# A change to a kernel

A Trainium2 kernel in raw Bass. Each change is traced through the code before it is run; then its result is given, and at the end why.

## The inputs

The reference program's inputs, by name, type and shape:

~~~text
x: float32 [8, 128, 128]
cond_1024: float32 [8, 128]
ctx_1024: float32 [8, 120, 128]
L0_xcond_w_ada: float32 [128, 1152]
L0_xcond_b_ada: float32 [1152]
L0_xcond_w_qkv: float32 [128, 384]
L0_xcond_b_qkv: float32 [384]
L0_xcond_w_so: float32 [128, 128]
L0_xcond_b_so: float32 [128]
L0_xcond_w_q: float32 [128, 128]
L0_xcond_b_q: float32 [128]
L0_xcond_w_kv: float32 [128, 256]
L0_xcond_b_kv: float32 [256]
L0_xcond_w_co: float32 [128, 128]
L0_xcond_b_co: float32 [128]
L0_xcond_w_m1: float32 [128, 1024]
L0_xcond_b_m1: float32 [1024]
L0_xcond_w_m2: float32 [512, 128]
L0_xcond_b_m2: float32 [128]
L1_xcond_W_mod: float32 [128, 768]
L1_xcond_b_mod: float32 [768]
L1_xcond_W_qkv: float32 [128, 384]
L1_xcond_b_qkv: float32 [384]
L1_xcond_W_proj: float32 [128, 128]
L1_xcond_b_proj: float32 [128]
L1_xcond_W_qc: float32 [128, 128]
L1_xcond_b_qc: float32 [128]
L1_xcond_W_kvc: float32 [128, 256]
L1_xcond_b_kvc: float32 [256]
L1_xcond_W_cproj: float32 [128, 128]
L1_xcond_b_cproj: float32 [128]
L1_xcond_W_mlp1: float32 [128, 512]
L1_xcond_b_mlp1: float32 [512]
L1_xcond_W_mlp2: float32 [512, 128]
L1_xcond_b_mlp2: float32 [128]
L2_xcond_Wq: float32 [128, 128]
L2_xcond_bq: float32 [128]
L2_xcond_Wkv: float32 [128, 256]
L2_xcond_bkv: float32 [256]
L2_xcond_Wp: float32 [128, 128]
L2_xcond_bp: float32 [128]
L2_xcond_Wss_q: float32 [128, 256]
L2_xcond_bss_q: float32 [256]
L2_xcond_Wss_kv: float32 [128, 256]
L2_xcond_bss_kv: float32 [256]
L3_xcond_ln1_w: float32 [256, 128]
L3_xcond_ln1_b: float32 [256]
L3_xcond_ln2_w: float32 [256, 128]
L3_xcond_ln2_b: float32 [256]
L3_xcond_ln3_w: float32 [256, 128]
L3_xcond_ln3_b: float32 [256]
L3_xcond_qkv_w: float32 [384, 128]
L3_xcond_sa_out_w: float32 [128, 128]
L3_xcond_q_w: float32 [128, 128]
L3_xcond_k_w: float32 [128, 128]
L3_xcond_v_w: float32 [128, 128]
L3_xcond_ca_out_w: float32 [128, 128]
L3_xcond_ffn_w1: float32 [512, 128]
L3_xcond_ffn_b1: float32 [512]
L3_xcond_ffn_w2: float32 [128, 512]
L3_xcond_ffn_b2: float32 [128]
~~~

## The kernel

This version passes the check below. Parts that the changes do not touch are left out, as marked.

~~~python
from contextlib import ExitStack
import numpy as np
import concourse.bass as bass
from concourse import mybir
F32 = mybir.dt.float32
BF16 = mybir.dt.bfloat16
ALU = mybir.AluOpType
ACT = mybir.ActivationFunctionType
AX = mybir.AxisListType.X
B, L, C, LC = 8, 128, 128, 120
H = 16
D = C // H
G = 4
J = H // G
SHIFT = 32
# ... lines 16 to 21 stand in the diff
NMOD = len(MODS)
NVEC = 2 * NMOD + GATED
class Blk:
    def __init__(self, kind, name, mod=None, eps=1e-6, windows=1, ctx=None, rope=False, bias=True, gate=None, act=None):
        self.kind, self.name, self.mod, self.eps, self.windows = kind, name, mod, eps, windows
        self.ctx, self.rope, self.bias, self.gate, self.act = ctx, rope, bias, gate, act
        self.attn = kind != "mlp"
        self.keys = LC if ctx is not None else L
BLOCKS = [
    Blk("soft", "sa0", mod=0, windows=2, gate=0),
    Blk("topk", "xa0", mod=1, ctx=0, gate=1),
    Blk("mlp", "ml0", mod=2, gate=2, act=ACT.Silu),
    Blk("soft", "sa1", mod=3, gate=3),
    Blk("soft", "xa1", ctx=1),
# ... lines 36 to 41 left out
NBLK = len(BLOCKS)
BIASED = [n for n, k in enumerate(BLOCKS) if k.bias and k.attn]
# ... lines 44 to 55 left out
for _k in BLOCKS:
    for _w, _n in ((("q", 1), ("k", 1), ("v", 1), ("o", 1)) if _k.attn
                   else (("b1", CH * (2 if _k.act == ACT.Silu else 1)), ("b2", 1))):
        if _k.bias:
# ... lines 60 to 68 stand in the diff
        def sem(name):
            return ctx.enter_context(nc.semaphore(name))
        def sems(name, n=G):
            return [sem(f"{name}{i}") for i in range(n)]
        bank_a = [ctx.enter_context(nc.psum_tensor(f"bank_a{i}", [128, 512], F32)) for i in range(2)]
        bank_b = [ctx.enter_context(nc.psum_tensor(f"bank_b{i}", [128, 512], F32)) for i in range(2)]
        bank_o = ctx.enter_context(nc.psum_tensor("bank_o", [128, 512], F32))
        bank_p = ctx.enter_context(nc.psum_tensor("bank_p", [128, 512], F32))
        bank_f = ctx.enter_context(nc.psum_tensor("bank_f", [128, 512], F32))
# ... lines 78 to 81 left out
        c_sb = sb("c_sb", [128, CTOT])
# ... lines 83 to 86 left out
        mods = sb("mods", [128, NVEC * B])
        bprime = sb("bprime", [128, NBLK])
        gbias = sb("gbias", [128, GATED * B])
# ... lines 90 to 96 left out
        half_neg = sb("half_neg", [128, 2 * B])
        ident = c_sb[:, 0:128]
# ... lines 99 to 106 stand in the diff
        rstd = sb("rstd", [128, 2])
        xn = [sb(f"xn{i}", [128, C]) for i in range(2)]
        ht = [sb(f"ht{i}", [128, L]) for i in range(2)]
        cslot = [sb(f"cslot{i}", [128, LC]) for i in range(2)]
# ... lines 111 to 120 stand in the diff
        mres = sb("mres", [128, H])
        mparts = sb("mparts", [128, 3 * H], BF16)
        mt = sb("mt", [128, L], BF16)
        pt = [sb(f"pt{i}", [128, 512]) for i in range(2)]
        ot = sb("ot", [128, 2 * L])
        rec = sb("rec", [128, H])
# ... lines 127 to 136 left out
        x_in, w_in, small_in, wmod_in, ctx_in = sem("x_in"), sems("w_in", 5), sem("small_in"), sem("wmod_in"), sem("ctx_in")
        silu_c, consts_made, pads_zero, pads_made = sem("silu_c"), sem("consts_made"), sem("pads_zero"), sem("pads_made")
        mods_mm, mods_add, mods_made, bp_mm, bp_made = (
            sem("mods_mm"), sem("mods_add"), sem("mods_made"), sem("bp_mm"), sem("bp_made"))
        gb_made = sem("gb_made")
        c_stat, c_aggr, c_eps, c_rstd, c_norm, c_tr, c_out = (
# ... lines 143 to 151 stand in the diff
        t8_done, tmr_done, t16_done, s3_done, mask_done, p_done = (
            sems("t8_done"), sems("tmr_done"), sems("t16_done"), sems("s3_done"), sems("mask_done"), sems("p_done"))
        b_done, pt_done, pv_done = sems("b_done"), sems("pt_done"), sems("pv_done", G - 1)
        o_done, o_free = sem("o_done"), sem("o_free")
        otn_done, rec_done, on_done, ont_done, ontc_done = (
            sem("otn_done"), sem("rec_done"), sem("on_done"), sem("ont_done"), sem("ontc_done"))
        y_done, yt_done, yb_done, xadd_done = sem("y_done"), sem("yt_done"), sem("yb_done"), sem("xadd_done")
        act_done, hid_done = sem("act_done"), sem("hid_done")
        stored = sem("stored")
        def before(n, *kinds):
# ... lines 162 to 167 stand in the diff
            return before(n, "soft")
        def topk_(n):
# ... lines 170 to 176 left out
        class At:
            def __init__(self, eng, n, c, i=None, held=None):
                self.eng, self.n, self.c, self.i, self.held = eng, n, c, i, held
                self.k, self.u = BLOCKS[n], c % 2
            def value(self, scale, add):
                if self.i is None:
                    return scale * self.c + add
                key = (scale, scale * self.c + add)
                if key not in self.held:
                    self.held[key] = self.eng.snap(self.i * (2 * scale) + key[1])
                    self.eng.compute_val(self.held[key])
                return self.held[key]
            def span(self, width, at=0):
                return bass.ds(self.value(width, at), width)
# ... lines 191 to 202 stand in the diff
        def pipeline(eng, step):
# ... lines 204 to 220 stand in the diff
        def bcol(k, what, at=0):
            c = BCOL[k.name, what] + at
            return b_sb[:, c:c + 1]
        def heads4(ap, n):
            return ap.rearrange("p (j n) -> p j n", n=n)
# ... lines 226 to 231 left out
        def _(sp):
# ... lines 233 to 236 left out
            sp.dma_start(wmod_sb[:], wmod).then_inc(wmod_in, 16)
            sp.dma_start(ctx_sb[0][:], ctx_t).then_inc(ctx_in, 16)
            sp.dma_start(ctxn_sb[:].rearrange("p (b c) -> p b c", b=B), ctx_n.rearrange("b s c -> s b c")).then_inc(ctx_in, 16)
            lo = 0
# ... lines 241 to 248 stand in the diff
        @block.gpsimd
        def _(pool):
# ... lines 251 to 256 stand in the diff
                for t in vpad:
                    last = nc.gpsimd.memset(t[:].rearrange("p (g r) -> p g r", g=G)[:, :, 64 * j + 32 + j:64 * j + 33 + j], 1.0)
# ... lines 259 to 274 left out
            def rstd_of(a):
                u = a.u
                a.wait(aggr_done, all_(a.n), carry=(pads_made, 1))
                a.wait(xn_done, all_(a.n), 2, carry=(pads_made, 1))
                nc.gpsimd.tensor_scalar(vareps[:, u:u + 1], mv[:, 2 * u + 1:2 * u + 2], a.k.eps, None, ALU.add).then_inc(eps_done, 1)
                a.wait(eps_done, all_(a.n))
                nc.gpsimd.tensor_tensor(rstd[:, u:u + 1], vareps[:, u:u + 1], half_neg[:, 0:1], ALU.pow).then_inc(rstd_done, 1)
            def context_of(a):
                if a.k.ctx is None:
                    return
                if a.k.ctx and a.first:
                    pool.wait_ge(c_out, 10)
                if a.k.ctx == 0 and a.first:
# ... lines 288 to 308 stand in the diff
                for g in range(G):
                    cols = slice(g * J * LC, (g + 1) * J * LC)
                    a.wait(s3_done[g], topk_(a.n), carry=(pads_made, 1))
                    nc.gpsimd.tensor_scalar(s3[:, cols], s3[:, cols], TAKEN, None, ALU.is_le).then_inc(mask_done[g], 1)
                    a.wait(mask_done[g], topk_(a.n))
# ... lines 314 to 329 stand in the diff
        @block.scalar
        def _(sc):
            sc.dma_start(x_sb[0:L - SHIFT, :].rearrange("p (b c) -> p b c", b=B), x[:, SHIFT:L, :].rearrange("b t c -> t b c")).then_inc(x_in, 16)
            sc.dma_start(x_sb[L - SHIFT:L, :].rearrange("p (b c) -> p b c", b=B), x[:, 0:SHIFT, :].rearrange("b t c -> t b c")).then_inc(x_in, 16)
# ... lines 334 to 349 left out
            def modulate(a):
                a.wait(xnt_done, all_(a.n))
                a.wait(proj_done, all_(a.n), 2)
                if a.k.mod is None:
                    nc.scalar.activation(ht[a.u][:], bank_p[:, 0:L], ACT.Copy).then_inc(ht_done, 1)
# ... lines 355 to 371 stand in the diff
                    for j in range(J):
                        last = nc.scalar.activation(
                            dst[rows, :].rearrange("p (g r) -> p g r", g=G)[:, :, 72 * j:72 * j + D],
                            bank_m[rows, 128:256].rearrange("p (g j d) -> p g j d", g=G, j=J)[:, :, j, :], ACT.Copy)
                last.then_inc(v_done, 1)
# ... lines 377 to 429 left out
            def heads_out(a):
# ... lines 431 to 433 left out
                nc.scalar.activation(ont[:], bank_f[:, 0:L], ACT.Copy).then_inc(ontc_done, 1)
            def branch_out(a):
                if not a.k.attn:
# ... lines 437 to 456 stand in the diff
                if done is not None:
                    branch_out(done)
                if attn:
# ... lines 460 to 465 stand in the diff
            pipeline(sc, step)
        @block.vector
        def _(ve):
# ... lines 469 to 485 left out
            for e in range(2):
                for b in range(B):
                    last = nc.vector.tensor_scalar(
                        cnorm[:, (e * B + b) * C:(e * B + b + 1) * C], ctxn_sb[:, b * C:(b + 1) * C], cmv[:, 2 * b:2 * b + 1],
# ... lines 490 to 499 stand in the diff
                nc.vector.bn_aggr(mv[:, 2 * u:2 * u + 2], stat[:, 6 * u:6 * u + 6]).then_inc(aggr_done, 1)
            def normalise(a):
                u = a.u
                a.wait(rstd_done, all_(a.n))
                a.wait(xnt_done, all_(a.n), 2)
                nc.vector.tensor_scalar(xn[u][:], x_sb[:, a.span(C)], mv[:, 2 * u:2 * u + 1], rstd[:, u:u + 1],
                                        ALU.subtract, ALU.mult).then_inc(xn_done, 1)
            def rotate(a):
                if not (a.k.attn and a.k.rope):
                    return
# ... lines 510 to 516 stand in the diff
                last.then_inc(ropec_done, 1)
                for at, m, c, s in parts:
                    last = nc.vector.tensor_tensor(ropes[:, at:at + m], bank_p[:, 256 + at:256 + at + m], c_sb[:, CCOL[s]:CCOL[s] + m], ALU.mult)
# ... lines 520 to 527 stand in the diff
                a.wait(mparts_done, soft_(a.n), 1)
                nc.vector.tensor_reduce(nmax[:, g * J:(g + 1) * J], heads4(bank_a[g % 2][:, 0:J * n], n), AX, ALU.max,
                                        negate=True).then_inc(a_free[g], 1)
            def split(a):
                base = soft_(a.n)
# ... lines 533 to 566 left out
            def row_stage(a, g):
                if a.k.kind == "soft":
                    maximum(a, g)
                elif a.k.kind == "topk":
                    take_top(a, g)
            def divide(a):
                if not a.k.attn:
                    return
                a.wait(otn_done, attn_(a.n))
# ... lines 576 to 582 stand in the diff
            def add(a):
                a.wait(yb_done, all_(a.n))
                nc.vector.tensor_tensor(x_sb[:, a.span(C)], x_sb[:, a.span(C)], bank_f[:, 0:C], ALU.add).then_inc(xadd_done, 1)
            def hidden_gate(a):
# ... lines 587 to 590 left out
                for c in range(CH):
                    last = nc.vector.scalar_tensor_tensor(
# ... lines 593 to 634 stand in the diff
            pe.wait_ge(wmod_in, 16)
            pe.wait_ge(silu_c, 1)
            for v in range(NVEC):
                m = v % NMOD if v < 2 * NMOD else v - 2 * NMOD
                src = cond_sb if MODS[m].startswith("L3") else scond_sb
                last = nc.tensor.matmul(bank_p[:, v * B:(v + 1) * B], wmod_sb[:, v * C:(v + 1) * C], src[:], start=True, stop=True)
            last.then_inc(mods_mm, 1)
            for i in range(4):
                if i % 2 == 0:
                    pe.wait_ge(c_norm, i // 2 + 1)
                bank = (bank_b[0], bank_b[1], bank_o, bank_f)[i]
                for r in range(4):
# ... lines 647 to 660 stand in the diff
                if a.first:
                    if a.n and BLOCKS[a.n - 1].attn:
                        pe.wait_ge(qk_done, attn_(a.n))
# ... lines 664 to 670 stand in the diff
                a.wait(ht_done, all_(a.n))
# ... lines 672 to 682 stand in the diff
                        pe.wait_ge(mt_done, soft_(a.n))
                elif k.kind == "soft":
                    a.wait(mt_done, soft_(a.n), 1)
                nc.tensor.matmul(bank_m[0:n, 128:256], src, w(k, "v"), start=True, stop=True).then_inc(proj_done, 1)
            def scores_by_row(a, g):
                u, k = a.u, a.k
# ... lines 689 to 703 stand in the diff
                    return
                a.wait(mparts_done, soft_(a.n), carry=(consts_made, 1))
                a.wait(v_done, attn_(a.n), carry=(consts_made, 1))
                nc.tensor.transpose(bank_m[0:3 * H, 0:L // 2].bitcast(BF16), mparts[:], identb[:]).then_inc(mpt_done, 1)
            def scores_by_key(a, g):
# ... lines 709 to 713 left out
                if k.kind == "topk":
                    a.wait(p_done[g], topk_(a.n))
                    for j in range(J):
                        h = g * J + j
                        last = nc.tensor.transpose(bank[0:LC, j * L:(j + 1) * L], pn[:, h * LC:(h + 1) * LC], ident)
                    last.then_inc(b_done[g], 1)
# ... lines 720 to 740 stand in the diff
                n = k.keys
                q = L // k.windows
                a.wait(pt_done[g], attn_(a.n))
# ... lines 744 to 754 left out
                last.then_inc(pv_done[g] if g < G - 1 else o_done, 1)
            def sums_back(a):
# ... lines 757 to 765 stand in the diff
            def heads_back(a):
                if not a.k.attn:
# ... lines 768 to 770 left out
            def project_out(a):
# ... lines 772 to 774 left out
                nc.tensor.matmul(bank_f[:, 0:L], w(a.k, "o"), ont[:], start=True, stop=True).then_inc(y_done, 1)
            def branch_back(a):
                if a.k.attn:
# ... lines 778 to 784 stand in the diff
                    return
                u, k = a.u, a.k
                a.wait(ht_done, all_(a.n))
# ... lines 788 to 799 left out
            def down(a):
# ... lines 801 to 805 left out
                src = hid[u] if k.act == ACT.Silu else act[u]
                a.wait(o_free, all_(a.n), 1)
# ... lines 808 to 827 stand in the diff
                if done is not None:
# ... lines 829 to 846 stand in the diff
                if rows:
                    scores_by_row(nxt, 2)
                    scores_by_row(nxt, 3)
# ... lines 850 to 868 stand in the diff
def kernel(**inputs):
    import concourse.bacc as bacc
    from concourse.bass_utils import run_bass_kernel_spmd
    a = {k: np.asarray(v) for k, v in inputs.items()}
    def l0(s): return a["L0_xcond_" + s]
    def l1(s): return a["L1_xcond_" + s]
    def l2(s): return a["L2_xcond_" + s]
    def l3(s): return a["L3_xcond_" + s]
    def cut(m, i): return m[..., i * C:(i + 1) * C]
# ... lines 878 to 882 left out
    wmod = np.concatenate([cut(m[0], i) for m, i in scales + shifts + gates], axis=1)
    bmod = np.stack([cut(m[1], i) for m, i in scales + shifts + gates], axis=1)
# ... lines 885 to 908 stand in the diff
    arrays = {
        "x": a["x"], "cond_t": a["cond_1024"].T, "ctx_n": ctx, "ctx_t": ctx.transpose(2, 0, 1).reshape(C, B * LC),
# ... lines 911 to 913 left out
    arrays = {f"in_{k}": np.ascontiguousarray(v) for k, v in arrays.items()}
# ... lines 915 to 920 stand in the diff
~~~

## The check

Each version is built for the chip and then run in the instruction-level simulator with its race detector on. The run must end, and the outputs must be finite and agree with the reference within bounds. A version can fail by a data race, a semaphore race, a deadlock, NaN or inf, wrong values, a read of memory that it has not written, or a refusal by the build. The simulator fills memory that was never written with NaN and refuses most reads of bytes that still belong to an earlier tile.

## Change 1, to the kernel above

~~~diff
--- before.py
+++ after.py
@@ -16,6 +16,11 @@
 HID = 512
 CH = HID // C
 SCALE = float(D) ** -0.5
+S = H // 2
+R = 2 * D
+PARTS = 3
+Q_SLOTS = [(0, 3, 1), (0, 3, 1), (0, 2, 1)]
+K_SLOTS = [(0, 1, 3), (1, 1, 3), (2, 1, 2)]
 TAKEN = -3.0e38
 MODS = ["L0a", "L0c", "L0m", "L1a", "L1m", "L2q", "L2kv", "L31", "L32", "L33"]
 GATED = 5
@@ -60,9 +65,9 @@
             BCOL[_k.name, _w] = _at
             _at += _n
 BTOT = _at
-CCOL = {"ident": 0, "headmask": 128, "sel": 132, "cos": 148, "sin": 276, "cosc": 404, "sinc": 524, "groupmask": 644}
-CTOT = CCOL["groupmask"] + G
-def build(nc, x, cond_t, ctx_n, ctx_t, wmod, bmod, wts, bias, consts, out):
+CCOL = {"ident": 0, "headmask": 128, "sel": 130, "cos": 146, "sin": 274, "cosc": 402, "sinc": 522}
+CTOT = 642
+def build(nc, x, cond_t, ctx_n, ctx_t, wmod, bmod, wts, bias, consts, out, scratch):
     with ExitStack() as ctx:
         def sb(name, shape, dt=F32):
             return ctx.enter_context(nc.sbuf_tensor(name, shape, dt))
@@ -99,8 +104,7 @@
         identb = sb("identb", [128, 128], BF16)
         selcol = c_sb[:, CCOL["sel"]:CCOL["sel"] + H]
         sel = sb("sel", [128, H * 128], BF16)
-        headmask = c_sb[:, CCOL["headmask"]:CCOL["headmask"] + J]
-        groupmask = c_sb[:, CCOL["groupmask"]:CCOL["groupmask"] + G]
+        headmask = [c_sb[:, CCOL["headmask"] + j:CCOL["headmask"] + j + 1] for j in range(2)]
         stat = sb("stat", [128, 2 * 6])
         mv = sb("mv", [128, 2 * 2])
         vareps = sb("vareps", [128, 2])
@@ -111,10 +115,11 @@
         qk = [sb(f"qk{i}", [128, 2 * L]) for i in range(2)]
         ropec = sb("ropec", [128, 2 * L])
         ropes = sb("ropes", [128, 2 * L])
-        qbd = [sb(f"qbd{i}", [128, J * L]) for i in range(2)]
-        kbd = [sb(f"kbd{i}", [128, J * L]) for i in range(2)]
-        qgr = [sb(f"qgr{i}", [128, G * L]) for i in range(2)]
-        kgr = [sb(f"kgr{i}", [128, G * L]) for i in range(2)]
+        parts = [sb(f"parts{i}", [128, PARTS * 2 * L], BF16) for i in range(2)]
+        pres = sb("pres", [128, 2 * L])
+        qst = [sb(f"qst{i}", [128, S * L], BF16) for i in range(2)]
+        kst = [sb(f"kst{i}", [128, S * L], BF16) for i in range(2)]
+        qbd = [sb(f"qbd{i}", [128, 2 * S * L], BF16) for i in range(2)]
         vpad = [sb(f"vpad{i}", [128, H * 64]) for i in range(2)]
         vwin = [[sb(f"vwin{w}_{i}", [128, H * 64]) for i in range(2)] for w in range(2)]
         nmax = sb("nmax", [128, H])
@@ -143,9 +148,11 @@
             sem("c_stat"), sem("c_aggr"), sem("c_eps"), sem("c_rstd"), sem("c_norm"), sem("c_tr"), sem("c_out"))
         st_done, aggr_done, eps_done, rstd_done, xn_done = (
             sem("st_done"), sem("aggr_done"), sem("eps_done"), sem("rstd_done"), sem("xn_done"))
-        xnt_done, ht_done, proj_done = sem("xnt_done"), sem("ht_done"), sem("proj_done")
+        xnt_done, ht_done, qkp_done, proj_done = sem("xnt_done"), sem("ht_done"), sem("qkp_done"), sem("proj_done")
+        ph_done, pr_done, pm_done, parts_done = sem("ph_done"), sem("pr_done"), sem("pm_done"), sem("parts_done")
+        parts_out, q_in, k_in = sems("parts_out", 2), sems("q_in", 2), sems("k_in", 2)
         ctx_copied, ropec_done, ropes_done = sem("ctx_copied"), sem("ropec_done"), sem("ropes_done")
-        qk_done, v_done, kbd_done, qbd_done = sem("qk_done"), sem("v_done"), sem("kbd_done"), sem("qbd_done")
+        qk_done, v_done, qbd_done = sem("qk_done"), sem("v_done"), sem("qbd_done")
         a_done, a_free = sems("a_done"), sems("a_free")
         m1_done, r1_done, m2_done, mparts_done = sem("m1_done"), sem("r1_done"), sem("m2_done"), sem("mparts_done")
         mpt_done, mt_done = sem("mpt_done"), sem("mt_done")
@@ -162,6 +169,8 @@
             return B * sum(k.kind in kinds for k in BLOCKS[:n])
         def all_(n):
             return B * n
+        def xadd_(n):
+            return all_(n) + 1
         def attn_(n):
             return before(n, "soft", "topk")
         def soft_(n):
@@ -191,12 +200,20 @@
             def one(self, at):
                 return bass.ds(self.value(1, at), 1)
             def wait(self, semaphore, base, back=0, carry=None):
-                if self.i is None and base + self.c + 1 - back <= 0:
-                    return
-                value = self.value(1, base + 1 - back)
+                count = self.count(base, back)
                 if carry and self.i is not None:
                     self.eng.wait_ge(*carry)
-                self.eng.wait_ge(semaphore, value)
+                self.wait_count(semaphore, count)
+            def count(self, base, back=0):
+                return self.value(1, base + 1 - back)
+            def wait_count(self, semaphore, count):
+                if self.i is not None or count > 0:
+                    self.eng.wait_ge(semaphore, count)
+            def wait_dma(self, semaphores, base, dmas, back=0):
+                self.wait_count(semaphores[self.u], self.count_dma(base, dmas, back))
+            def count_dma(self, base, dmas, back=0):
+                unit = 16 * dmas
+                return self.value(unit // 2, unit * (base // 2 + 1 - back // 2) - unit // 2 * self.u)
             @property
             def first(self):
                 return self.i is None and self.c == 0
@@ -204,17 +221,18 @@
             def fixed(n, c):
                 n, c = n + c // B, c % B
                 return At(eng, n, c) if 0 <= n < NBLK else None
-            step(None, None, fixed(0, 0), fixed(0, 1))
+            near = (-1, 0, 1, 2, 3)
+            for c in (-3, -2, -1):
+                step(*(fixed(0, c + d) for d in near))
             for n in range(NBLK):
-                for c in (0, 1):
-                    step(*(fixed(n, c + d) for d in (-1, 0, 1, 2)))
+                step(*(fixed(n, d) for d in near))
                 with eng.Fori(0, 2) as i:
-                    for c in (2, 3):
+                    for c in (1, 2):
                         held = {}
-                        step(*(At(eng, n, c + d, i, held) for d in (-1, 0, 1, 2)))
-                for c in (6, 7):
-                    step(*(fixed(n, c + d) for d in (-1, 0, 1, 2)))
-            step(fixed(NBLK, -1), None, None, None)
+                        step(*(At(eng, n, c + d, i, held) for d in near))
+                for c in (5, 6, 7):
+                    step(*(fixed(n, c + d) for d in near))
+            step(fixed(NBLK, -1), None, None, None, None)
         def w(k, what, n=C, at=0):
             c = WCOL[k.name, what] + at
             return w_sb[:, c:c + n]
@@ -241,8 +259,30 @@
             for s, hi in zip(w_in[1:], WSPLIT[1:]):
                 lo = WSPLIT[w_in.index(s) - 1]
                 sp.dma_start(w_sb[:, lo:hi], wts[:, lo:hi]).then_inc(s, 16)
+            part_of = [scratch[u].rearrange("p q f t -> f (p q) t") for u in range(2)]
+            def parts_to_slots(a):
+                if not a.k.attn:
+                    return
+                u, base = a.u, attn_(a.n)
+                made, used = a.count(base), a.count(base, 2)
+                out, read = a.count_dma(base, 1), a.count_dma(base, len(Q_SLOTS), 2)
+                a.wait_count(parts_done, made)
+                a.wait_count(q_in[u], read)
+                a.wait_count(k_in[u], read)
+                sp.dma_start(part_of[u], parts[u][:].rearrange("f (pq t) -> f pq t", t=L)).then_inc(parts_out[u], 16)
+                a.wait_count(parts_out[u], out)
+                for i, (tensor, slots, sem_in) in enumerate(((qst[u], Q_SLOTS, q_in[u]), (kst[u], K_SLOTS, k_in[u]))):
+                    a.wait_count((qbd_done, b_done[G - 1])[i], used)
+                    at = 0
+                    for first, n, times in slots:
+                        src = scratch[u][first:first + n, i].rearrange("p (r s) t -> p r (s t)", s=S)
+                        if times > 1:
+                            src = src.broadcast_to([times, R, S * L])
+                        sp.dma_start(tensor[at:at + n * times * R, :], src).then_inc(sem_in, 16)
+                        at += n * times * R
+            pipeline(sp, lambda done, now, nxt, aft, far: parts_to_slots(aft) if aft is not None else None)
             for b in range(B):
-                sp.wait_ge(xadd_done, all_(NBLK - 1) + b + 1)
+                sp.wait_ge(xadd_done, xadd_(NBLK - 1) + b + 1)
                 sp.dma_start(out[b, SHIFT:L, :], x_sb[0:L - SHIFT, b * C:(b + 1) * C]).then_inc(stored, 16)
                 sp.dma_start(out[b, 0:SHIFT, :], x_sb[L - SHIFT:L, b * C:(b + 1) * C]).then_inc(stored, 16)
             sp.wait_ge(stored, 2 * 16 * B)
@@ -251,6 +291,8 @@
             for t in vpad + vwin[0] + vwin[1]:
                 nc.gpsimd.memset(t[:], 0.0)
             nc.gpsimd.memset(mt[:], 0.0)
+            for t in qk:
+                nc.gpsimd.memset(t[:], 0.0)
             nc.gpsimd.memset(half_neg[:], -0.5).then_inc(pads_zero, 1)
             pool.wait_ge(pads_zero, 1)
             for j in range(J):
@@ -288,21 +330,23 @@
                     pool.wait_ge(ctx_in, 32)
                 a.wait(proj_done, all_(a.n), 2)
                 nc.gpsimd.tensor_copy(cslot[a.u][:], ctx_sb[a.k.ctx][:, a.span(LC)]).then_inc(ctx_copied, 1)
-            def head_blocks(a):
-                if not a.k.attn:
-                    return
-                u, n = a.u, a.k.keys
-                a.wait(qk_done, attn_(a.n))
-                a.wait(o_done, all_(a.n), 2)
-                def spread(dst, at, m, mask):
-                    return nc.gpsimd.tensor_tensor(
-                        heads4(dst[:, 0:4 * m], m), qk[u][:, None, at:at + m].broadcast_to([128, 4, m]),
-                        mask[:, :, None].broadcast_to([128, 4, m]), ALU.mult)
-                spread(qgr[u], 0, L, groupmask)
-                spread(kbd[u], L, n, headmask).then_inc(kbd_done, 1)
-                if a.k.kind == "soft":
-                    spread(kgr[u], L, n, groupmask)
-                    spread(qbd[u], 0, L, headmask).then_inc(qbd_done, 1)
+            def split_qk(a):
+                if not a.k.attn:
+                    return
+                u, base, n = a.u, attn_(a.n), 2 * L
+                high, middle, low = (parts[u][:, p * n:(p + 1) * n] for p in range(PARTS))
+                out = a.count_dma(base, 1, 2)
+                a.wait(qk_done, base, carry=(pads_made, 1))
+                if a.i is not None:
+                    pool.wait_ge(pads_made, 1)
+                a.wait_count(parts_out[u], out)
+                nc.gpsimd.tensor_copy(high, qk[u][:]).then_inc(ph_done, 1)
+                a.wait(ph_done, base)
+                nc.gpsimd.tensor_tensor(pres[:], qk[u][:], high, ALU.subtract).then_inc(pr_done, 1)
+                a.wait(pr_done, base, carry=(pads_made, 1))
+                nc.gpsimd.tensor_copy(middle, pres[:]).then_inc(pm_done, 1)
+                a.wait(pm_done, base)
+                nc.gpsimd.tensor_tensor(low, pres[:], middle, ALU.subtract).then_inc(parts_done, 1)
             def keep_top(a):
                 if a.k.kind != "topk":
                     return
@@ -314,16 +358,12 @@
                     a.wait(a_free[g], attn_(a.n))
                     a.wait(b_done[g], attn_(a.n), 1)
                     nc.gpsimd.tensor_tensor(pn[:, cols], ex[:, cols], s3[:, cols], ALU.mult).then_inc(p_done[g], 1)
-            def step(done, now, nxt, aft):
-                if now is None and nxt is not None:
-                    rstd_of(nxt)
-                    context_of(nxt)
+            def step(done, now, nxt, aft, far):
                 if aft is not None:
-                    rstd_of(aft)
-                if nxt is not None:
-                    head_blocks(nxt)
-                if aft is not None:
-                    context_of(aft)
+                    split_qk(aft)
+                if far is not None:
+                    rstd_of(far)
+                    context_of(far)
                 if nxt is not None:
                     keep_top(nxt)
             pipeline(pool, step)
@@ -355,17 +395,22 @@
                 else:
                     nc.scalar.activation(ht[a.u][:], bank_p[:, 0:L], ACT.Identity, bias=mods[:, a.one((NMOD + a.k.mod) * B)],
                                          scale=mods[:, a.one(a.k.mod * B)]).then_inc(ht_done, 1)
-            def qkv_out(a):
+            def qk_out(a):
+                if not a.k.attn or a.k.rope:
+                    return
+                u, n, k = a.u, a.k.keys, a.k
+                a.wait(qkp_done, attn_(a.n))
+                a.wait(parts_done, attn_(a.n), 2)
+                if a.first and a.n == 0:
+                    sc.wait_ge(pads_made, 1)
+                nc.scalar.activation(qk[u][:, 0:L], bank_p[:, 0:L], ACT.Identity, bias=bcol(k, "q"))
+                nc.scalar.activation(qk[u][:, L:L + n], bank_p[:, L:L + n], ACT.Identity, bias=bcol(k, "k")).then_inc(qk_done, 1)
+            def v_out(a):
                 if not a.k.attn:
                     return
                 u, n, k = a.u, a.k.keys, a.k
                 a.wait(proj_done, all_(a.n))
                 a.wait(o_done, all_(a.n), 2)
-                if a.first and a.n == 0:
-                    sc.wait_ge(pads_made, 1)
-                if not k.rope:
-                    nc.scalar.activation(qk[u][:, 0:L], bank_p[:, 0:L], ACT.Identity, bias=bcol(k, "q"))
-                    nc.scalar.activation(qk[u][:, L:L + n], bank_p[:, L:L + n], ACT.Identity, bias=bcol(k, "k")).then_inc(qk_done, 1)
                 for wd in range(k.windows):
                     rows = slice(64 * wd, 64 * wd + 64) if k.windows == 2 else slice(0, n)
                     dst = vwin[wd][u] if k.windows == 2 else vpad[u]
@@ -437,20 +482,21 @@
                     return
                 a.wait(y_done, attn_(a.n))
                 gated(a, yt[:], bank_f[:, 0:L]).then_inc(yt_done, 1)
-            def step(done, now, nxt, aft):
+            def step(done, now, nxt, aft, far):
                 attn = now is not None and now.k.attn
-                if nxt is not None:
-                    modulate(nxt)
+                if aft is not None:
+                    modulate(aft)
                 if attn:
                     maxima_out(now)
+                if aft is not None:
+                    qk_out(aft)
+                if attn:
                     weights_out(now, 0)
                 if nxt is not None:
-                    qkv_out(nxt)
+                    v_out(nxt)
                 if attn:
                     weights_out(now, 1)
                 if done is not None:
-                    if done.first and done.n == 0:
-                        sc.wait_ge(gb_made, 1)
                     heads_out(done)
                 if attn:
                     weights_out(now, 2)
@@ -460,6 +506,8 @@
                     weights_out(now, 3)
                 if now is not None:
                     result_out(now)
+                    if now.first and now.n == 0:
+                        sc.wait_ge(gb_made, 1)
                 if nxt is not None:
                     top_exp(nxt)
                     hidden_out(nxt)
@@ -490,10 +538,11 @@
                         crstd[:, e * B + b:e * B + b + 1], ALU.subtract, ALU.mult)
                 last.then_inc(c_norm, 1)
             ve.wait_ge(x_in, 32)
+            nc.vector.tensor_copy(rec[:, 0:1], ident[:, 0:1]).then_inc(xadd_done, 1)
             def stats(a):
                 u = a.u
                 if a.n:
-                    a.wait(xadd_done, all_(a.n - 1))
+                    a.wait(xadd_done, xadd_(a.n - 1))
                 a.wait(rstd_done, all_(a.n), 2)
                 nc.vector.bn_stats(stat[:, 6 * u:6 * u + 6], x_sb[:, a.span(C)]).then_inc(st_done, 1)
                 a.wait(st_done, all_(a.n), carry=(x_in, 32))
@@ -510,7 +559,7 @@
                 u, n, base = a.u, a.k.keys, rope_(a.n)
                 parts = [(0, L, "cos", "sin")]
                 parts.append((L, n, "cosc", "sinc") if a.k.ctx is not None else (L, n, "cos", "sin"))
-                a.wait(proj_done, all_(a.n))
+                a.wait(qkp_done, attn_(a.n))
                 a.wait(qk_done, attn_(a.n), 1)
                 for at, m, c, s in parts:
                     last = nc.vector.tensor_tensor(ropec[:, at:at + m], bank_p[:, at:at + m], c_sb[:, CCOL[c]:CCOL[c] + m], ALU.mult)
@@ -520,8 +569,17 @@
                 last.then_inc(ropes_done, 1)
                 a.wait(ropec_done, base)
                 a.wait(ropes_done, base)
-                a.wait(o_done, all_(a.n), 2)
+                a.wait(parts_done, attn_(a.n), 2)
                 nc.vector.tensor_tensor(qk[u][:, 0:L + n], ropec[:, 0:L + n], ropes[:, 0:L + n], ALU.add).then_inc(qk_done, 1)
+            def spread(a):
+                if not a.k.attn:
+                    return
+                u = a.u
+                a.wait_dma(q_in, attn_(a.n), len(Q_SLOTS))
+                a.wait(b_done[G - 1], attn_(a.n), 2)
+                for j in range(2):
+                    last = nc.vector.tensor_scalar(qbd[u][:, j * S * L:(j + 1) * S * L], qst[u][:], headmask[j], None, ALU.mult)
+                last.then_inc(qbd_done, 1)
             def maximum(a, g):
                 n = L // a.k.windows if a.k.ctx is None else LC
                 a.wait(a_done[g], attn_(a.n))
@@ -576,7 +634,6 @@
                 f = bank_f[:, 0:4 * 64].rearrange("p (g r) -> p g r", g=G)
                 nc.vector.reciprocal(rec[:].rearrange("p (g j) -> p g j", g=G), f[:, :, 32:36]).then_inc(rec_done, 1)
                 a.wait(rec_done, attn_(a.n))
-                a.wait(ont_done, attn_(a.n), 1)
                 nc.vector.tensor_tensor(
                     on[:].rearrange("p (g j d) -> p g j d", g=G, j=J), f[:, :, 0:32].rearrange("p g (j d) -> p g j d", d=D),
                     rec[:].rearrange("p (g j) -> p g j", g=G)[:, :, :, None].broadcast_to([128, G, J, D]), ALU.mult).then_inc(on_done, 1)
@@ -593,42 +650,40 @@
                         out=hid[u][:, c * L:(c + 1) * L], in0=bank_a[u][:, c * L:(c + 1) * L], scalar=bcol(a.k, "b1", CH + c),
                         in1=act[u][:, c * L:(c + 1) * L], op0=ALU.add, op1=ALU.mult)
                 last.then_inc(hid_done, 1)
-            def step(done, now, nxt, aft):
+            def attention_biases():
+                ve.wait_ge(bp_mm, 1)
+                for i, n in enumerate(BIASED):
+                    nc.vector.tensor_tensor(bprime[:, n:n + 1], bank_f[:, i:i + 1], bcol(BLOCKS[n], "o"), ALU.add)
+                for n, k in enumerate(BLOCKS):
+                    if not k.attn:
+                        last = nc.vector.tensor_copy(bprime[:, n:n + 1], bcol(k, "b2"))
+                last.then_inc(bp_made, 1)
+                ve.wait_ge(bp_made, 1)
+                for n, k in enumerate(BLOCKS):
+                    if k.gate is not None:
+                        gate = mods[:, (2 * NMOD + k.gate) * B:(2 * NMOD + k.gate + 1) * B]
+                        last = nc.vector.tensor_scalar(gbias[:, k.gate * B:(k.gate + 1) * B], gate, bprime[:, n:n + 1], None, ALU.mult)
+                last.then_inc(gb_made, 1)
+            def step(done, now, nxt, aft, far):
+                if now is not None and now.first and now.n == 0:
+                    attention_biases()
                 if done is not None:
                     divide(done)
-                if now is None and nxt is not None:
-                    stats(nxt)
-                    normalise(nxt)
+                if far is not None:
+                    stats(far)
                 if aft is not None:
-                    stats(aft)
-                if nxt is not None:
-                    rotate(nxt)
-                if aft is not None:
-                    normalise(aft)
-                if nxt is not None:
-                    row_stage(nxt, 0)
+                    rotate(aft)
+                if far is not None:
+                    normalise(far)
                 if done is not None:
                     add(done)
                 if nxt is not None:
-                    for g in range(1, G):
+                    spread(nxt)
+                    for g in range(G):
                         row_stage(nxt, g)
                     if nxt.k.kind == "soft":
                         split(nxt)
                     hidden_gate(nxt)
-                if now is None and nxt is not None:
-                    ve.wait_ge(bp_mm, 1)
-                    for i, n in enumerate(BIASED):
-                        nc.vector.tensor_tensor(bprime[:, n:n + 1], bank_f[:, i:i + 1], bcol(BLOCKS[n], "o"), ALU.add)
-                    for n, k in enumerate(BLOCKS):
-                        if not k.attn:
-                            last = nc.vector.tensor_copy(bprime[:, n:n + 1], bcol(k, "b2"))
-                    last.then_inc(bp_made, 1)
-                    ve.wait_ge(bp_made, 1)
-                    for n, k in enumerate(BLOCKS):
-                        if k.gate is not None:
-                            gate = mods[:, (2 * NMOD + k.gate) * B:(2 * NMOD + k.gate + 1) * B]
-                            last = nc.vector.tensor_scalar(gbias[:, k.gate * B:(k.gate + 1) * B], gate, bprime[:, n:n + 1], None, ALU.mult)
-                    last.then_inc(gb_made, 1)
             pipeline(ve, step)
         @block.tensor
         def _(pe):
@@ -647,14 +702,17 @@
                     at = (4 * i + r) * C
                     last = nc.tensor.transpose(bank[:, r * LC:(r + 1) * LC], cnorm[:, at:at + C], c_sb[0:LC, 0:LC])
                 last.then_inc(c_tr, 1)
-            for s in w_in:
-                pe.wait_ge(s, 16)
-            pe.wait_ge(c_out, 10)
-            for i, n in enumerate(BIASED):
-                last = nc.tensor.matmul(bank_f[:, i:i + 1], w(BLOCKS[n], "o"), bcol(BLOCKS[n], "v"), start=True, stop=True)
-            last.then_inc(bp_mm, 1)
+            pe.wait_ge(w_in[0], 16)
             pe.wait_ge(mods_made, 1)
             pe.wait_ge(consts_made, 1)
+            def rest_of_setup():
+                for s in w_in[1:]:
+                    pe.wait_ge(s, 16)
+                pe.wait_ge(c_out, 10)
+                for i, n in enumerate(BIASED):
+                    last = nc.tensor.matmul(bank_f[:, i:i + 1], w(BLOCKS[n], "o"), bcol(BLOCKS[n], "v"), start=True, stop=True)
+                last.then_inc(bp_mm, 1)
+                pe.wait_ge(bp_made, 1)
             def transpose_x(a):
                 a.wait(xn_done, all_(a.n))
                 a.wait(ht_done, all_(a.n), 1)
@@ -664,7 +722,7 @@
                 elif a.k.attn:
                     a.wait(qk_done, attn_(a.n), 1)
                 nc.tensor.transpose(bank_p[:, 0:L], xn[a.u][:], ident).then_inc(xnt_done, 1)
-            def project(a):
+            def project_qk(a):
                 if not a.k.attn:
                     return
                 u, k, n = a.u, a.k, a.k.keys
@@ -672,11 +730,17 @@
                 if k.ctx is not None:
                     a.wait(ctx_copied, cross_(a.n))
                 src = cslot[u][:, 0:n] if k.ctx is not None else ht[u][:]
-                nc.tensor.matmul(bank_p[:, 0:L], w(k, "q"), ht[u][:], start=True, stop=True)
-                nc.tensor.matmul(bank_p[:, L:L + n], w(k, "k"), src, start=True, stop=True)
+                last = nc.tensor.matmul(bank_p[:, 0:L], w(k, "q"), ht[u][:], start=True, stop=True)
+                last = nc.tensor.matmul(bank_p[:, L:L + n], w(k, "k"), src, start=True, stop=True)
                 if k.rope:
                     nc.tensor.matmul(bank_p[:, 256:256 + L], w(k, "qr"), ht[u][:], start=True, stop=True)
-                    nc.tensor.matmul(bank_p[:, 384:384 + n], w(k, "kr"), src, start=True, stop=True)
+                    last = nc.tensor.matmul(bank_p[:, 384:384 + n], w(k, "kr"), src, start=True, stop=True)
+                last.then_inc(qkp_done, 1)
+            def project_v(a):
+                if not a.k.attn:
+                    return
+                u, k, n = a.u, a.k, a.k.keys
+                src = cslot[u][:, 0:n] if k.ctx is not None else ht[u][:]
                 a.wait(v_done, attn_(a.n), 1)
                 if a.first:
                     if a.n:
@@ -689,15 +753,18 @@
                 nw = k.windows
                 n = L // nw if k.ctx is None else LC
                 if g == 0:
-                    a.wait(kbd_done, attn_(a.n))
+                    a.wait(qbd_done, attn_(a.n))
+                    a.wait_dma(k_in, attn_(a.n), len(K_SLOTS))
                 if a.first and g == 0 and a.n and BLOCKS[a.n - 1].act == ACT.Silu:
                     pe.wait_ge(hid_done, mlp_(a.n))
                 a.wait(a_free[g - 2], attn_(a.n), 0 if g >= 2 else 1)
                 for wd in range(nw):
-                    out_rows = slice(64 * wd, 64 * wd + 64) if nw == 2 else slice(0, L)
-                    rhs = heads4(kbd[u][:, 0:J * k.keys], k.keys)[:, :, wd * n:(wd + 1) * n]
-                    queries = qgr[u][:, g * L + out_rows.start:g * L + out_rows.stop]
-                    last = nc.tensor.matmul(bank_a[g % 2][out_rows, 0:J * n], queries, rhs, start=True, stop=True)
+                    rows = slice(64 * wd, 64 * wd + 64) if nw == 2 else slice(0, L)
+                    for j in range(J):
+                        s, hj = g * 2 + j // 2, j % 2
+                        last = nc.tensor.matmul(
+                            bank_a[g % 2][rows, j * n:(j + 1) * n], qbd[u][:, (hj * S + s) * L + rows.start:(hj * S + s) * L + rows.stop],
+                            kst[u][:, s * L + wd * n:s * L + wd * n + n], start=True, stop=True)
                 last.then_inc(a_done[g], 1)
             def maxima_in(a):
                 if a.k.kind != "soft":
@@ -720,21 +787,25 @@
                     return
                 nw = k.windows
                 n, q = (L // nw if k.ctx is None else LC), L // nw
-                if g == 0:
-                    a.wait(qbd_done, soft_(a.n))
                 for wd in range(nw):
-                    out_rows = slice(n * wd, n * wd + n)
-                    rhs = heads4(qbd[u][:], L)[:, :, wd * q:(wd + 1) * q]
-                    nc.tensor.matmul(bank[out_rows, 0:J * q], kgr[u][:, g * k.keys + n * wd:g * k.keys + n * wd + n], rhs,
-                                     start=True, stop=False, skip_group_check=True)
+                    for s in (2 * g, 2 * g + 1):
+                        queries = qbd[u][:].rearrange("p (j s t) -> p j s t", j=2, s=S)[:, :, s, wd * q:(wd + 1) * q]
+                        at = s % 2 * 2 * q
+                        nc.tensor.matmul(bank[n * wd:n * wd + n, at:at + 2 * q], kst[u][:, s * L + n * wd:s * L + n * wd + n], queries,
+                                         start=s == 2 * g, stop=False, skip_group_check=True)
+            def less_maxima(a, g):
+                k = a.k
+                if k.kind == "topk":
+                    return
+                nw = k.windows
+                n, q = (L // nw if k.ctx is None else LC), L // nw
                 if g == 0:
                     a.wait(mt_done, soft_(a.n), carry=(consts_made, 1))
                 for wd in range(nw):
-                    out_rows = slice(n * wd, n * wd + n)
                     for j in range(J):
                         h = g * J + j
-                        last = nc.tensor.matmul(bank[out_rows, j * q:(j + 1) * q], sel[:, h * 128:h * 128 + n], mt[:, wd * q:(wd + 1) * q],
-                                                start=False, stop=True, skip_group_check=True)
+                        last = nc.tensor.matmul(bank_b[g % 2][n * wd:n * wd + n, j * q:(j + 1) * q], sel[:, h * 128:h * 128 + n],
+                                                mt[:, wd * q:(wd + 1) * q], start=False, stop=True, skip_group_check=True)
                 last.then_inc(b_done[g], 1)
             def weigh(a, g):
                 u, k = a.u, a.k
@@ -757,9 +828,7 @@
                 if not a.k.attn:
                     return
                 a.wait(o_free, all_(a.n))
-                a.wait(xadd_done, all_(a.n), 1)
-                if a.first and a.n == 0:
-                    pe.wait_ge(bp_made, 1)
+                a.wait(xadd_done, xadd_(a.n), 1)
                 for i in range(2):
                     last = nc.tensor.transpose(bank_f[:, i * L:(i + 1) * L], ot[:, i * L:(i + 1) * L], ident)
                 last.then_inc(otn_done, 1)
@@ -778,7 +847,7 @@
                     a.wait(yt_done, attn_(a.n))
                 else:
                     a.wait(o_free, all_(a.n))
-                    a.wait(xadd_done, all_(a.n), 1)
+                    a.wait(xadd_done, xadd_(a.n), 1)
                 nc.tensor.transpose(bank_f[:, 0:C], yt[:], ident).then_inc(yb_done, 1)
             def hidden(a):
                 if a.k.attn:
@@ -808,20 +877,28 @@
                 for c in range(CH):
                     last = nc.tensor.matmul(bank_o[:, 0:L], w(k, "w2", C, c * C), src[:, c * L:(c + 1) * L], start=(c == 0), stop=(c == CH - 1))
                 last.then_inc(o_done, 1)
-            def step(done, now, nxt, aft):
+            def step(done, now, nxt, aft, far):
                 attn = now is not None and now.k.attn
                 rows = nxt is not None and nxt.k.attn
-                if nxt is not None:
-                    transpose_x(nxt)
+                if aft is not None:
+                    transpose_x(aft)
+                if now is not None and now.first and now.n == 0:
+                    rest_of_setup()
+                if attn:
+                    scores_by_key(now, 0)
                 if done is not None:
                     sums_back(done)
                 if attn:
                     maxima_in(now)
-                    scores_by_key(now, 0)
+                    scores_by_key(now, 1)
+                if aft is not None:
+                    project_qk(aft)
+                if attn:
+                    less_maxima(now, 0)
                 if nxt is not None:
-                    project(nxt)
-                if attn:
-                    scores_by_key(now, 1)
+                    project_v(nxt)
+                if attn:
+                    less_maxima(now, 1)
                     weigh(now, 0)
                 elif now is not None:
                     down(now)
@@ -829,18 +906,18 @@
                     heads_back(done)
                 if attn:
                     scores_by_key(now, 2)
+                    less_maxima(now, 2)
                     weigh(now, 1)
                 if done is not None:
                     project_out(done)
                 if attn:
                     scores_by_key(now, 3)
-                if rows:
-                    scores_by_row(nxt, 0)
-                if attn:
+                    less_maxima(now, 3)
                     weigh(now, 2)
                 if done is not None:
                     branch_back(done)
                 if rows:
+                    scores_by_row(nxt, 0)
                     scores_by_row(nxt, 1)
                 if attn:
                     weigh(now, 3)
@@ -850,19 +927,20 @@
                 elif nxt is not None:
                     hidden(nxt)
             pipeline(pe, step)
+FEATURES = np.array([D * (2 * s + r // D) + r % D for r in range(R) for s in range(S)])
 def shape_constants():
     c = np.zeros((128, CTOT), np.float32)
     p = np.arange(128)
     c[:, 0:128] = np.eye(128)
-    c[p, CCOL["headmask"] + p // D % J] = 1.0
-    c[p, CCOL["groupmask"] + p // (D * J)] = 1.0
+    c[p, CCOL["headmask"] + p % R // D] = 1.0
     r = np.arange(3 * H)
     c[r, CCOL["sel"] + r % H] = 1.0
     half = D // 2
     inv = (1.0 / np.float32(10000.0) ** (np.arange(half, dtype=np.float32) / np.float32(half))).astype(np.float32)
-    sign = np.where(p % D < half, -1.0, 1.0).astype(np.float32)[:, None]
+    feature = FEATURES % D
+    sign = np.where(feature < half, -1.0, 1.0).astype(np.float32)[:, None]
     for cs, sn, pos in (("cos", "sin", (np.arange(L) + SHIFT) % L), ("cosc", "sinc", np.arange(LC))):
-        ang = pos.astype(np.float32)[None, :] * inv[p % half][:, None]
+        ang = pos.astype(np.float32)[None, :] * inv[feature % half][:, None]
         c[:, CCOL[cs]:CCOL[cs] + len(pos)] = np.cos(ang)
         c[:, CCOL[sn]:CCOL[sn] + len(pos)] = np.sin(ang) * sign
     return c
@@ -885,24 +963,29 @@
     swap = (np.arange(C) // D) * D + (np.arange(C) + D // 2) % D
     def down(m): return m.reshape(CH, C, C).transpose(1, 0, 2).reshape(C, HID)
     def cols(v): return list(v.reshape(-1, C))
+    def biases(v, n):
+        return [u[FEATURES] if i < n else u for i, u in enumerate(cols(v))]
+    def spread(m, n, extra=slice(None)):
+        return np.concatenate([cut(m, i)[:, extra][:, FEATURES] if i < n else cut(m, i) for i in range(m.shape[1] // C)], axis=1)
+    qkv3 = l3("qkv_w").T
     w = {
-        "sa0": [cut(l0("w_qkv"), 0), cut(l0("w_qkv"), 1), cut(l0("w_qkv"), 2), l0("w_so")],
-        "xa0": [l0("w_q"), l0("w_kv"), l0("w_co")],
+        "sa0": [spread(l0("w_qkv"), 2), l0("w_so")],
+        "xa0": [spread(l0("w_q"), 1), spread(l0("w_kv"), 1), l0("w_co")],
         "ml0": [l0("w_m1"), down(l0("w_m2"))],
-        "sa1": [l1("W_qkv"), l1("W_proj")],
-        "xa1": [l1("W_qc"), l1("W_kvc"), l1("W_cproj")],
+        "sa1": [spread(l1("W_qkv"), 2), l1("W_proj")],
+        "xa1": [spread(l1("W_qc"), 1), spread(l1("W_kvc"), 1), l1("W_cproj")],
         "ml1": [l1("W_mlp1"), down(l1("W_mlp2"))],
-        "xa2": [l2("Wq"), l2("Wkv"), l2("Wp")],
-        "sa3": [cut(l3("qkv_w").T, 0), cut(l3("qkv_w").T, 1), cut(l3("qkv_w").T, 0)[:, swap], cut(l3("qkv_w").T, 1)[:, swap],
-                cut(l3("qkv_w").T, 2), l3("sa_out_w").T],
-        "xa3": [l3("q_w").T, l3("k_w").T, l3("q_w").T[:, swap], l3("k_w").T[:, swap], l3("v_w").T, l3("ca_out_w").T],
+        "xa2": [spread(l2("Wq"), 1), spread(l2("Wkv"), 1), l2("Wp")],
+        "sa3": [spread(qkv3[:, 0:2 * C], 2), spread(qkv3[:, 0:2 * C], 2, swap), cut(qkv3, 2), l3("sa_out_w").T],
+        "xa3": [spread(l3("q_w").T, 1), spread(l3("k_w").T, 1), spread(l3("q_w").T, 1, swap), spread(l3("k_w").T, 1, swap),
+                l3("v_w").T, l3("ca_out_w").T],
         "ml3": [l3("ffn_w1").T, down(l3("ffn_w2").T)],
     }
     bs = {
-        "sa0": cols(l0("b_qkv")) + cols(l0("b_so")), "xa0": cols(l0("b_q")) + cols(l0("b_kv")) + cols(l0("b_co")),
-        "ml0": cols(l0("b_m1")) + cols(l0("b_m2")), "sa1": cols(l1("b_qkv")) + cols(l1("b_proj")),
-        "xa1": cols(l1("b_qc")) + cols(l1("b_kvc")) + cols(l1("b_cproj")), "ml1": cols(l1("b_mlp1")) + cols(l1("b_mlp2")),
-        "xa2": cols(l2("bq")) + cols(l2("bkv")) + cols(l2("bp")), "sa3": [], "xa3": [],
+        "sa0": biases(l0("b_qkv"), 2) + cols(l0("b_so")), "xa0": biases(l0("b_q"), 1) + biases(l0("b_kv"), 1) + cols(l0("b_co")),
+        "ml0": cols(l0("b_m1")) + cols(l0("b_m2")), "sa1": biases(l1("b_qkv"), 2) + cols(l1("b_proj")),
+        "xa1": biases(l1("b_qc"), 1) + biases(l1("b_kvc"), 1) + cols(l1("b_cproj")), "ml1": cols(l1("b_mlp1")) + cols(l1("b_mlp2")),
+        "xa2": biases(l2("bq"), 1) + biases(l2("bkv"), 1) + cols(l2("bp")), "sa3": [], "xa3": [],
         "ml3": cols(l3("ffn_b1")) + cols(l3("ffn_b2")),
     }
     ctx = a["ctx_1024"]
@@ -915,6 +998,7 @@
     nc = bacc.Bacc("TRN2", target_bir_lowering=False, num_devices=1)
     args = [nc.dram_tensor(k, v.shape, mybir.dt.from_np(v.dtype), kind="ExternalInput").ap() for k, v in arrays.items()]
     args.append(nc.dram_tensor("out_0", (B, L, C), F32, kind="ExternalOutput").ap())
+    args.append(nc.dram_tensor("scratch", (2, PARTS, 2, C, L), BF16, kind="Internal").ap())
     build(nc, *args)
     r = run_bass_kernel_spmd(nc, [arrays], core_ids=[0])
     return r.results[0]["out_0"]
~~~

### Trace

1. Hunks in diff order.
 - Constants: S=8, R=16, PARTS=3, slot lists.
 - CCOL moves, CTOT=642, `headmask` becomes two columns, `scratch` is added.
 - kbd/qgr/kgr go; bf16 parts, qst, kst, qbd and fp32 `pres` come. Semaphores qkp_done, ph/pr/pm/parts_done, parts_out, q_in, k_in are new; kbd_done goes.
 - `xadd_` adds 1; wait is split into count helpers; the pipeline becomes five deep.
 - SP moves parts to scratch and on to slots. Pool zeroes qk and runs `split_qk`.
 - Scalar splits qkv_out; vector adds `spread` and moves the biases; PE splits project and scores_by_key and moves setup.
 - Host reorders features and adds the DRAM scratch.

2. Pipeline. Prologue c=-3 gives far=(0,0); -2 gives aft=0, far=1; -1 gives nxt=0, aft=1, far=2. Each block runs c=0, loop c=1,2 over two trips (1,2 then 3,4), then 5,6,7. The last loop trip has far=4+3=7, inside the block. The tail has done=(NBLK-1,7). Every position is visited once per role.
 `first` needs `i is None and c == 0`. Position 0 is far at step 5, aft at 6, nxt at 7, now at 0, all static. As done it sits in the loop, so a `done.first` test would be dead. The gb_made wait moved to `now.first`, at the end of scalar step 0, before heads_out(0). The bp_made wait sits in rest_of_setup. Both survive.

3. Counts. `count_dma` gives unit*((c-u)/2 + base/2 + 1 - back/2). For 3 DMAs and c=0 that is 48; for c=3, u=1: 24*3+48-24=96, two full sets. The loop adds 48 per trip of two positions. Correct. All three q DMAs share q_in[u], so only 48k is meaningful; the next set waits `a.wait_count(q_in[u], read)`, so sets cannot mix. The Trainium skill's DMA page makes the full increment the only proof of landing, and full increments are what is awaited.
 xadd_done has one extra increment from the rec copy, and stats, sums_back, branch_back and SP all use `xadd_`. At done c=0 in the loop the wait is 1, not 0. The copy reads `ident`; its load wait lies in left-out vector lines.

4. Slots. scratch[u] is [3,2,128,128]; "p (r s) t" with s=8 gives r=16 rows of 1024. `FEATURES` puts head 2s+r//8, feature r%8 at r*8+s. Q slots are parts 0,1,2,0,1,2,0,1 and K slots 0,0,0,1,1,1,2,2: 8*16=128 partitions, the eight largest of nine products. In scores_by_row, s=2g+j//2 and hj=j%2 give head 4g+j. Headmask `p % R // D` selects the proper half. Weights, biases, cos/sin and the swapped copies are permuted alike; v is not. Constants: 130+16=146, +128=274, +128=402, +120=522, +120=642. Values agree.
 The source is [3,16,1024] and the destination [48,1024]; element counts and row order agree. Whether the builder takes differing ranks is not shown.

5. Are 120-key tiles read unwritten? split_qk reads all 256 columns while qk_out writes 248. The added qk memset precedes `pads_zero`, and scalar waits pads_made at (0,0). Closed.

6. Reuse of buffers.
 - qk[u]: rewritten after `a.wait(parts_done, attn_(a.n), 2)`; the last reader of qk is the pr_done subtract, which Pool awaited.
 - pres: single. The next write follows `a.wait(ph_done, base)`, on an instruction issued after the earlier low subtract; each Q7 core takes its shares in order, and completion needs all eight.
 - parts[u]: rewritten after parts_out back 2.
 - scratch[u]: rewritten after q_in and k_in back 2.
 - qst[u]: awaits qbd_done back 2.
 - kst[u]: awaits b_done[3] back 2. For soft that increment follows scores_by_key(3); for topk it follows all row scores. The Trainium skill's TensorE page says matmuls complete in program order.
 - qbd[u]: spread has the same b_done wait.
 - `on`: the dropped ont_done wait is covered, because add(done) waits yb_done, later on PE than heads_back, before the next divide.

7. PSUM accumulation. scores_by_key writes columns 0:2q with start on s=2g, then 2q:4q with start=False. The first clears the bits of the whole bank in its quadrants, so the second overwrites; less_maxima then adds on set bits. The two windows use separate quadrants. Between scores_by_key(0) and less_maxima(0) stands scores_by_key(1), in the other bank. Column order is 2*(s%2)+hj=j. This is the legal pattern of the Trainium skill's PSUM page.

8. PSUM collisions. bank_p: project_qk follows ht_done, evacuation follows qkp_done, the next transpose_x waits qk_done. bank_m: maxima_in waits v_done(now); project_v(nxt) comes after less_maxima(now,0), which waits mt_done. bank_b, bank_o and bank_f held setup transposes; rest_of_setup waits c_out 10 before scores_by_key(0), while earlier PE steps touch only bank_p, bank_m and bank_a. The bias matmuls in bank_f are read before bp_made, which PE awaits. Closed.

9. Can a middle step c deadlock? PE transpose_x(c+2) needs xn from vector step c-1. Scalar modulate, then PE scores 0, sums_back(c-1), maxima_in, scores 1, project_qk; sums_back needs only earlier o_free and xadd. Scalar maxima_out, qk_out(c+2); Pool split_qk(c+2), then rstd_of(c+3) on stats the vector already issued. Vector divide, stats, rotate, normalise, add; add needs yb_done, from PE before the row scores. PE scores_by_row(nxt,2) needs row_stage 0, after add and spread(nxt). Spread needs q_in(c+1), sent by SP in step c-1 after b_done[3](c-1). context_of(c+3) waits proj_done(c+1), made in PE step c before anything needing keep_top(c+1). No cycle. At step 0 vector waits bp_mm, PE waits bp_made, and neither precondition needs the other's later work.

10. Semaphore races: qk_done is incremented by scalar or vector. At a change to rope, rotate waits qk_done back 1; at a change away, transpose_x waits for it before the producing projection. Ordered.

11. Early weights: PE now starts on `pe.wait_ge(w_in[0], 16)` and uses sa0's q, k, v before step 0. WSPLIT's first bound is left out, so this stays open. rest_of_setup covers all other chunks before block 0's `o`.

12. Space: eight 2 KiB tiles leave (16 KiB); 3+1+4+4+8=20 KiB come. Growth is 4 KiB per partition; the total cannot be formed. Operands: bf16 matmul inputs with fp32 output, fp32 headmask pointers, and no Pool access to PSUM.

13. Weighing. No printed line yields a fault. The riskiest new access is the SP rewrite of kst[u] and qst[u] while PE and vector still use them; it is closed by `a.wait_count((qbd_done, b_done[G - 1])[i], used)`. Residual risks are the first weight chunk, DMA ranks and loop registers, all unseen. The forecast is a pass.

Verdict before the run: it passes the check (chance of passing: 75 in 100).

### Result

The version passed the check.

## Why change 1 passed

A near version produced NaN or inf:

~~~text
NonfiniteError: dt.float32@bank_b0_set:[[512, 120], [1, 512]]_acted has 120 nonfinite elements, 0.1953125%
~~~

From that version to this one (the hunks that bear on the fault; 3 others are left out):

~~~diff
--- before.py
+++ after.py
@@ -789,5 +793,5 @@
                         at = s % 2 * 2 * q
                         nc.tensor.matmul(bank[n * wd:n * wd + n, at:at + 2 * q], kst[u][:, s * L + n * wd:s * L + n * wd + n], queries,
-                                         start=True, stop=False, skip_group_check=True)
+                                         start=s == 2 * g, stop=False, skip_group_check=True)
             def less_maxima(a, g):
                 k = a.k
~~~

The weakest place is bank_b in the soft blocks. Two score matmuls write its column halves, then `less_maxima` adds the negated row maxima with `start=False`. The line that keeps this right is `start=s == 2 * g`: only the first matmul clears has_written. The second lands on clear bits in `2q:4q` and overwrites, and both halves keep their bits set for the addition.

The near version had `start=True` for both. The PSUM page's rule decides: `first_mm` clears the bits of the whole 2 KiB bank on the quadrants written, leaving the data. The second matmul therefore cleared the first one's columns `0:2q`, and `less_maxima` replaced those scores by the negated maximum alone. The exponential of that overflows where a maximum is very negative.

The message fits. It names bank_b0 after the activation, 120 of 120 × 512 elements, as many as one column over all 120 keys, and a score-free column holds one value for every key. That the bad elements are one column, lie in `0:2q` and are inf is likely; the message prints none of the three. The 3 other hunks between the versions are not printed here.

The trace in hindsight. The forecast was right. Step 7 decided it: it states the whole-bank clear, the overwrite of `2q:4q` and the later addition on set bits, which is the point where the near version broke.

Step 9 is false in "sent by SP in step c-1 after b_done[3](c-1)". The q transfers wait on `qbd_done` back 2; `b_done[G - 1]` gates the k transfers. The no-cycle finding stands. Step 12's "Growth is 4 KiB" omits c_sb shrinking from 648 to 642 columns: 20480 - 16384 - 24 = 4072 bytes.

The result settles, for build and simulator, the DMA ranks doubted in step 4, the first weight chunk in step 11 and the space total in step 12. Steps 3 and 11 rested on left-out lines. Behaviour on a chip was not run.

To carry over. When one accumulation region of a PSUM bank is filled by several matmuls before a later `start=False` addition, check that only the first matmul on those quadrants has `start=True`, because each start clears the written bits of the whole bank there, whichever columns it writes.
